# A change to a kernel

A Trainium2 kernel in raw Bass. Each change is traced through the code before it is run; then its result is given, and at the end why.

## The inputs

From the reference program:

~~~python
kernel_name = 'mk_vit_tower_cls_d2_tok_img1024_r4_cae09f'
~~~

The reference program's inputs, by name, type and shape:

~~~text
x: float32 [4, 5, 128, 128]
cls_tok: float32 [1, 1, 256]
L0_tok_W: float32 [320, 256]
L0_tok_gamma: float32 [256]
L0_attn_wq: float32 [256, 256]
L0_attn_wk_a: float32 [64, 256]
L0_attn_wk_b: float32 [256, 64]
L0_attn_wv_a: float32 [64, 256]
L0_attn_wv_b: float32 [256, 64]
L0_attn_wo: float32 [256, 256]
L0_ffn_W_r: float32 [256, 256]
L0_ffn_W_k: float32 [256, 256]
L0_ffn_W_v: float32 [256, 256]
L0_ffn_mu_r: float32 [256]
L0_ffn_mu_k: float32 [256]
L1_attn_Wq: float32 [256, 256]
L1_attn_bq: float32 [256]
L1_attn_Wk: float32 [256, 256]
L1_attn_bk: float32 [256]
L1_attn_Wv: float32 [256, 256]
L1_attn_bv: float32 [256]
L1_attn_Wo: float32 [256, 256]
L1_attn_bo: float32 [256]
L1_attn_R: float32 [16, 16]
L1_ffn_gate_w: float32 [256, 8]
L1_ffn_gate_b: float32 [8]
L1_ffn_sw1: float32 [1, 256, 512]
L1_ffn_sb1: float32 [1, 512]
L1_ffn_sw2: float32 [1, 256, 256]
L1_ffn_sb2: float32 [1, 256]
L1_ffn_rw1: float32 [8, 256, 512]
L1_ffn_rb1: float32 [8, 512]
L1_ffn_rw2: float32 [8, 256, 256]
L1_ffn_rb2: float32 [8, 256]
~~~

## The kernel

This version passes the check below. Parts that the changes do not touch are left out, as marked.

~~~python
from contextlib import ExitStack
import numpy as np
import concourse.bass as bass
from concourse import mybir
B = 4
T = 257
TP = 258
TC = 86
NC = 3
D = 256
NH = 16
HD = 16
KP = 107
NE = 8
EPS = 1e-5
F32 = mybir.dt.float32
F32R = mybir.dt.float32r
ALU = mybir.AluOpType
ACT = mybir.ActivationFunctionType
AX = mybir.AxisListType.X
W_COLS = {}
_at = 0
for _name, _n in (("lat", 2 * 128), ("q0", 2 * D), ("k0", D), ("v0", D), ("o0", 4 * D),
                  ("r", 2 * D), ("fk", 2 * D), ("fv", 2 * D),
                  ("q1", 2 * D), ("k1", 2 * D), ("v1", 2 * D), ("o1", 2 * D),
                  ("eb", D), ("gate", 2 * NE), ("sel", NE * 128)):
    W_COLS[_name] = (_at, _n)
    _at += _n
W_TOTAL = _at
EXPERT = 2 * 2 * D + 2 * D
PIECES = [("lat", "v0"), ("o0", "o0"), ("r", "fv"), ("q1", "k1"), ("v1", "o1"), ("eb", "sel")]
EARLY = 1
C_COLS = {}
_at = 0
for _name, _n in (("cos", D), ("sin", D), ("mask", 128), ("rbd", 128), ("ident", 128),
                  ("mu_r", 2), ("mu_k", 2), ("bq", 2), ("bk", 2), ("b1", 4 * (NE + 1))):
    C_COLS[_name] = (_at, _n)
    _at += _n
C_TOTAL = _at
R_COLS = {}
_at = 0
for _name, _n in (("gamma", D), ("bv", D), ("bo", D), ("gate_b", NE), ("before", NE * NE)):
    R_COLS[_name] = (_at, _n)
    _at += _n
R_TOTAL = _at
STAGGER = 6
FFN_START = 88
NORM = 2
LAG = 18
def walk():
    yield ("split", 0)
    yield ("tok", 0)
    yield ("tokn", 0)
    yield ("st", 0, 0)
    yield ("tok", 1)
    yield ("ln", 0, 0)
    yield ("xt", 0, 0)
    yield ("tokn", 1)
    yield ("st", 0, 1)
    yield ("tok", 2)
    yield ("q", 0)
    yield ("qsplit", 0)
    yield ("lat", 0)
    yield ("tokn", 2)
    yield ("st", 0, 2)
    yield ("k", 0)
    yield ("qsplit", 1)
    yield ("stk", 0)
    yield ("stk", 1)
    yield ("v", 0)
    yield ("tok", 3)
    yield ("ln", 0, 1)
    yield ("xt", 0, 1)
    yield ("tokn", 3)
    yield ("q", 1)
    yield ("qsplit", 2)
    yield ("lat", 1)
    yield ("st", 0, 3)
    yield ("k", 1)
    yield ("qsplit", 3)
    yield ("v", 1)
    yield ("stk", 2)
    def ffn(b):
        return ((("ln", 1, b),), (), (("xf", b),), (), (("mix", b),), (), (("mixl", b),), (), (("r", b),), (("fk", b),), (), (("fkl", b),), (), (),
                (("kv", b), ("st", 2, b)))
    for m in range(12 * 2 * B + LAG + 14):
        b = m // 24 + 1
        if m == 2:
            yield ("split", 1)
        if 1 < b < B:
            for at, step in ((0, ("ln", 0, b)), (1, ("xt", 0, b)), (3, ("q", b)), (3, ("qsplit", 2 * b)),
                             (4, ("lat", b)), (6, ("k", b)), (6, ("qsplit", 2 * b + 1)), (22, ("v", b))):
                if m % 24 == at:
                    yield step
        if m < 12 * 2 * B:
            yield ("p1", m // 12, m % 12)
        if m >= 13 and (m - 13) % 12 == 0 and (m - 13) // 12 < 2 * B:
            yield ("mT", (m - 13) // 12)
        k = m - LAG
        if 0 <= k < 12 * 2 * B:
            yield ("p2", k // 12, k % 12)
            if k % 12 == 11 and k // 12 + 3 < 2 * B:
                yield ("stk", k // 12 + 3)
        for t in range(NC):
            g, at = divmod(k - 5 - t, 6)
            if at == 0 and 0 <= g < 4 * B:
                yield ("pv", g // 2, g % 2, t)
        g, at = divmod(k - 7 - NORM, 6)
        if at == 0 and 0 <= g < 4 * B:
            yield ("pvn", g // 2, g % 2)
            yield ("osplit", g // 2, g % 2)
        if k >= 31 and (k - 31) % 24 == 0:
            yield ("wo", (k - 31) // 24)
            yield ("st", 1, (k - 31) // 24)
        if m in (72, 78, 84):
            yield ("split", 2 + (m - 72) // 6)
        for b in range(B - 1):
            if 0 <= m - FFN_START - 12 * b < len(ffn(b)):
                yield from ffn(b)[m - FFN_START - 12 * b]
    def layer1(b):
        return ((("ln", 2, b),), (("xt", 2, b),), (("q1", b), ("k1", b)),
                (("v1", b), ("sq", b)), (), (("ke", b), ("qe", b)), (), (("kT", b), ("z", b)),
                (("kvm", b),), (), (("zn", b), ("o", b), ("o1split", b)), (("o1l", b),), (("wo1", b), ("st", 3, b)), (),
                (("ln", 3, b),), (("xt", 3, b), ("xx", b)), (("gl", b),), (("gate", b),), (), (("cwT", b),))
    yield ("split", 5)
    for t in range(len(layer1(0)) + (B - 1) * STAGGER):
        for b in range(B):
            if 0 <= t - STAGGER * b < len(layer1(0)):
                yield from layer1(b)[t - STAGGER * b]
        if t < len(ffn(0)):
            yield from ffn(B - 1)[t]
    for n in range(3):
        yield ("split", 6 + n)
    for b in range(B):
        for e in range(NE + 1):
            yield ("expert", b, e)
            if b == 0 and e + 3 <= NE:
                yield ("split", 9 + e)
V_STEPS = {"tok", "xt", "lat", "p1", "mT", "pv", "wo", "fk", "kv", "v1", "kvm", "z", "o", "wo1", "gate", "cwT"}
A_STEPS = {"q", "k", "v", "p2", "xf", "r", "q1", "k1", "qe", "ke", "kT", "xx", "gl"}
LAST = {s for s in walk() if s[0] != "pv" or s[3] == NC - 1}
V_NO = {s: n for n, s in enumerate(s for s in walk() if s[0] in V_STEPS and s in LAST)}
A_NO = {s: n for n, s in enumerate(s for s in walk() if s[0] in A_STEPS)}
SMALL = {"lat", "mT", "pv", "gate", "cwT"}
RINGS = ([s for s in walk() if s[0] in V_STEPS | A_STEPS and s[0] not in SMALL],
         [s[0:3] for s in walk() if s[0] in SMALL and (s[0] != "pv" or s[3] == 0)])
RING_NO = {s: (ring, n) for ring in range(2) for n, s in enumerate(RINGS[ring])}
FREE_NO = {("pv",) + s[1:] if s[0] == "pvn" else s: n for n, s in enumerate(
    s for s in walk() if s[0] == "pvn" or s[0] in V_STEPS - {"pv"})}
ST_NO = {s: n for n, s in enumerate(s for s in walk() if s[0] in ("tok", "st"))}
XT_NO = {s: n for n, s in enumerate(s for s in walk() if s[0] == "xt")}
LN_NO = {s: n for n, s in enumerate(s for s in walk() if s[0] == "ln")}
def ln_before(step):
    same = [s for s in LN_NO if s[2] % 2 == step[2] % 2]
    n = same.index(step)
    return same[n - 1] if n else None
def transposed(ln):
    return ("xf", ln[2]) if ln[1] == 1 else ("xt",) + ln[1:]
def tower(nc, xp, w_tok, rows, cls_rows, consts, weights, experts, out):
    ctx = ExitStack()
    def sb(where, name, shape, dt=F32):
        return where.enter_context(nc.sbuf_tensor(name, shape, dt))
# ... lines 163 to 169 left out
    st = sb(ctx, "st", [TC, NC, 6])
# ... lines 171 to 178 left out
    X = sb(g0, "X", [TC, B, NC, D])
# ... lines 180 to 194 left out
    g1 = ExitStack()
    n_w0 = W_COLS["o0"][0]
    W0h = sb(g1, "W0h", [128, n_w0], F32R)
    W0l = sb(g1, "W0l", [128, n_w0], F32R)
    lath = sb(g1, "lath", [128, 2, TP], F32R)
    latl = sb(g1, "latl", [128, 2, TP], F32R)
    qf = sb(g1, "qf", [128, 2, 2, TP])
    wcos = sb(g1, "wcos", [128, 3, D])
    wsin = sb(g1, "wsin", [128, 3, D])
    mid0 = W_COLS["r"][0]
    n_mid = W_COLS["eb"][0] - mid0
    size1 = 2 * n_w0 + 8 * TP + 6 * D
    if size1 < 2 * n_mid:
        sb(g1, "room_mid", [128, 2 * n_mid - size1])
        size1 = 2 * n_mid
    g1.close()
    gm_ = ExitStack()
    Wmh = sb(gm_, "Wmh", [128, n_mid], F32R)
    Wml = sb(gm_, "Wml", [128, n_mid], F32R)
    if size1 > 2 * n_mid:
        sb(gm_, "room1", [128, size1 - 2 * n_mid])
    g2 = ExitStack()
    qh = sb(g2, "qh", [128, 2, 2, TP], F32R)
    ql = sb(g2, "ql", [128, 2, 2, TP], F32R)
    Qst2 = sb(g2, "Qst2", [128, 8, TP], F32R)
    Kst2 = sb(g2, "Kst2", [128, 8, TP], F32R)
    sb(g2, "pad", [128, 64])
    Vt0 = sb(g2, "Vt0", [TC, NC, NH, 32])
    g2.close()
    g3 = ExitStack()
    xf = sb(g3, "xf", [128, 2, TP + 1])
    dx = sb(g3, "dx", [128, 2, TP])
    xm = sb(g3, "xm", [128, 2, 2, TP])
    xmh = sb(g3, "xmh", [128, 2, 2, TP], F32R)
# ... lines 229 to 235 left out
    sizeA = 24 * TP + 96 + 2 * NC * D
# ... lines 237 to 240 left out
    Woh = sb(g2, "Woh", [128, 4 * D], F32R)
    Wol = sb(g2, "Wol", [128, 4 * D], F32R)
# ... lines 243 to 255 left out
    P = sb(gp_, "P", [TC, 2, 12, TP])
# ... lines 257 to 259 left out
    gp_.close()
    g2.close()
    g3 = ExitStack()
    q1f = sb(g3, "q1f", [128, 2, 2, 2, TP])
    q1s = sb(g3, "q1s", [128, 2, 2, TP])
    q1e = sb(g3, "q1e", [128, 2, 2, 2, TP])
    v1t = sb(g3, "v1t", [TC, NC, D])
    k1t = sb(g3, "k1t", [TC, NC, D])
    kvb = sb(g3, "kvb", [128, 2, 128])
    zz = sb(g3, "zz", [128, 2, TP])
    zl = sb(g3, "zl", [128, 2, TP])
    zr = sb(g3, "zr", [128, 2, TP])
    o1f = sb(g3, "o1f", [128, 2, TP])
    o1h = sb(g3, "o1h", [128, 2, 2, TP], F32R)
    o1l = sb(g3, "o1l", [128, 2, 2, TP], F32R)
    size3 = sizeA + 36 * TP + 2 * NC * D + 256
    g3.close()
    roomA.close()
    gm_.close()
    late_cols = 2 * (NE + 1 - EARLY) * EXPERT
    Wlh = sb(ctx, "Wlh", [128, NE + 1 - EARLY, EXPERT], F32R)
    Wll = sb(ctx, "Wll", [128, NE + 1 - EARLY, EXPERT], F32R)
    assert late_cols <= size1 + size3
    sb(ctx, "room2", [128, size1 + size3 - late_cols])
    Weh = sb(ctx, "Weh", [128, EARLY, EXPERT], F32R)
    Wel = sb(ctx, "Wel", [128, EARLY, EXPERT], F32R)
    n_eb = W_COLS["sel"][0] - W_COLS["eb"][0]
    Ebh = sb(ctx, "Ebh", [128, W_TOTAL - W_COLS["eb"][0]], F32R)
    Ebl = sb(ctx, "Ebl", [128, n_eb], F32R)
    XMh = sb(ctx, "XMh", [128, B, 2, TP], F32R)
    XMl = sb(ctx, "XMl", [128, B, 2, TP], F32R)
    XF = sb(ctx, "XF", [128, B, 2, TP])
    cwx = sb(ctx, "cwx", [128, B, TP], F32R)
    glf = sb(ctx, "glf", [NE, TP])
    glog = sb(ctx, "glog", [TC, NC, NE])
    gm = sb(ctx, "gm", [TC, NC])
    gs = sb(ctx, "gs", [TC, NC])
    gr = sb(ctx, "gr", [TC, NC])
    rank = sb(ctx, "rank", [TC, NC, NE])
    ge = sb(ctx, "ge", [TC, 2, NC, NE])
    gp = sb(ctx, "gp", [TC, NC, NE])
# ... lines 301 to 303 left out
    psum = [ctx.enter_context(nc.psum_tensor(f"unit{n}", [128, 2, 512], F32)) for n in range(4)]
    def unit_of(step):
        ring, n = RING_NO[step[0:3] if step[0] == "pv" else step]
        return psum[3][:, n % 2:n % 2 + 1, :] if ring else psum[n % 3]
    ACC, UP_A, UP_B, CWB = psum
    scratch = nc.dram_tensor("qk_scratch", [B, 2, 2, D, TP], F32, kind="Internal").ap()
    def sem(name):
        return ctx.enter_context(nc.semaphore(name))
# ... lines 312 to 318 left out
    w_hi, w_lo = sem("weights_high"), sem("weights_low")
    stats, rstd_ok, xn_ok = sem("stats_ready"), sem("rstd_ready"), sem("normalised")
# ... lines 321 to 329 left out
    o1_hi, o1_lo = sem("heads1_high"), sem("heads1_low")
# ... lines 331 to 341 left out
    def cc(name):
        a, n = C_COLS[name]
        return cst[:, a:a + n]
    def rr(name):
        a, n = R_COLS[name]
        return row[:, a:a + n]
    def piece(p):
        if p < len(PIECES):
            a, (z, n) = W_COLS[PIECES[p][0]][0], W_COLS[PIECES[p][1]]
            n = z + n - a
            if p == 0:
                return n, W0h[:, a:a + n], W0l[:, a:a + n], n
            if p == 1:
                return n, Woh[:, :], Wol[:, :], n
            if p < 5:
                return n, Wmh[:, a - mid0:a - mid0 + n], Wml[:, a - mid0:a - mid0 + n], n
            return n, Ebh[:, :], Ebl[:, :], n_eb
        e = p - len(PIECES)
        h, l, e = (Weh, Wel, e) if e < EARLY else (Wlh, Wll, e - EARLY)
        return EXPERT, h[:, e, :], l[:, e, :], EXPERT
    LAST_PROJ = ("v", B - 1)
    GRAM = ("wo1", B - 1)
    @block.sync
    def _(sp):
        def load_piece(p):
            if p >= 2:
                sp.wait_ge(w_lo, p - 1)
            n = piece(p)[0]
            if p < len(PIECES):
                a = W_COLS[PIECES[p][0]][0]
                src = weights[:, a:a + n]
            else:
                src = experts[p - len(PIECES)]
            sp.dma_start(stage[:, p % 2, 0:n], src).then_inc(s_stage[p % 2], 16)
        def store_qk(r):
            b, k = r // 2, r % 2
            sp.wait_ge(q_lo, r + 1)
            for part, src in ((0, qh), (1, ql)):
                sp.dma_start(scratch[b, k, part].rearrange("(c p) t -> p c t", p=128),
                             src[:, r % 2].bitcast(F32)).then_inc(s_scr[k], 16)
        def load_stacks(i):
            b, c, s = i // 2, i % 2, i % 3
            for k in range(2):
                sp.wait_ge(s_scr[k], 32 * (b + 1))
            if i >= 3:
                sp.wait_ge(a_full, A_NO["p2", i - 3, 11] + 1)
                sp.dma_start(Qst[s][96:98].bitcast(F32), Qst[s][64:66].bitcast(F32)).then_inc(s_stk[s], 16)
            for k, dst, parts in ((0, Qst, (0, 1, 0, 1)), (1, Kst, (0, 0, 1, 1))):
                for g, part in enumerate(parts):
                    src = scratch[b, k, part, 128 * c:128 * c + 128].rearrange("(h d) t -> d h t", d=HD)
                    sp.dma_start(dst[s][HD * g:HD * g + HD].bitcast(F32), src).then_inc(s_stk[s], 16)
        def move_max(i):
            sp.wait_ge(v_free, FREE_NO["mT", i] + 1)
            for part in range(2):
                sp.dma_start(Qst[i % 3][96 + part:97 + part].bitcast(F32),
                             nm[:, i % 2, part].bitcast(F32)).then_inc(s_mrow[i % 3], 16)
        sp.dma_start(wts[:, :, :], w_tok).then_inc(s_wt, 16)
        sp.dma_start(xps[:, :, 0, :], xp[:, :, 0, :]).then_inc(s_xp[0], 16)
# ... lines 400 to 408 left out
        for step in walk():
# ... lines 410 to 425 left out
    def _(pe):
        def unit(step):
            ring, n = RING_NO[step[0:3] if step[0] == "pv" else step]
            before = n - (2 if ring else 3)
            if before >= 0:
                last = RINGS[ring][before]
                if last[0] in V_STEPS:
                    pe.wait_ge(v_free, FREE_NO[last] + 1)
                else:
                    pe.wait_ge(a_free, A_NO[last] + 1)
            return unit_of(step)
        def exact(dst, lh, ll, rh, rl, first, last):
            pe.matmul(dst, lh, rh, start=first, stop=False)
            pe.matmul(dst, lh, rl, start=False, stop=False)
            return pe.matmul(dst, ll, rh, start=False, stop=last)
        def w(name, c, m=None):
            a, n = W_COLS[name]
            h, l = (W0h, W0l) if a < n_w0 else (Woh, Wol) if name == "o0" else (Wmh, Wml) if a < W_COLS["eb"][0] else (Ebh, Ebl)
            a -= 0 if a < n_w0 else n_w0 if name == "o0" else mid0 if a < W_COLS["eb"][0] else W_COLS["eb"][0]
            width = {"lat": 128, "gate": NE}.get(name, D)
            a += c * width
            if m is not None:
                a, width = a + 128 * m, 128
            return h[:, a:a + width], l[:, a:a + width]
        def tok(t):
            return slice(TC * t, TC * t + TC)
        def flat(u):
            return u[:, :, :].rearrange("p b n -> p (b n)")
        def transposes(u, src, step=None):
            for c in range(2):
                for t in range(NC):
                    ins = pe.transpose(u[:, c, tok(t)], src[:, t, 128 * c:128 * c + 128], cc("ident")[0:TC, 0:TC])
            return ins
        def token_major(u, lh, ll, name, halves=2):
            for t in range(NC):
                for c in range(halves):
                    ins = exact(flat(u)[0:TC, D * t:D * t + D], lh[:, c, tok(t)], ll[:, c, tok(t)],
                                *w(name, c), c == 0, c == halves - 1)
            return ins
        def feature_major(u, name, xh, xl, halves=2):
            for m in range(2):
                for c in range(halves):
                    ins = exact(u[:, m, 0:TP], *w(name, c, m), xh[:, c], xl[:, c], c == 0, c == halves - 1)
            return ins
        pe.wait_ge(s_wt, 16)
        for step in walk():
# ... lines 472 to 481 left out
            elif kind in ("xt", "xf"):
                s, b = step[1:] if kind == "xt" else (1, step[1])
                if LN_NO["ln", s, b] == 0:
                    pe.wait_ge(s_cst, 48)
                pe.wait_ge(xn_ok, LN_NO["ln", s, b] + 1)
                u = unit(step)
                transposes(u, xn[:, b % 2]).then_inc(v_full if kind == "xt" else a_full, 1)
            elif kind == "lat":
                b = step[1]
# ... lines 491 to 494 left out
            elif kind == "q":
                b = step[1]
                if b == 0:
                    pe.wait_ge(w_lo, 1)
                pe.wait_ge(v_free, FREE_NO["xt", 0, b] + 1)
                u = unit(step)
                feature_major(u, "q0", XTh[:, b % 2], XTl[:, b % 2]).then_inc(a_full, 1)
            elif kind == "k":
                b = step[1]
                pe.wait_ge(v_free, FREE_NO["lat", b] + 1)
                u = unit(step)
                feature_major(u, "k0", lath[:, b % 2:b % 2 + 1], latl[:, b % 2:b % 2 + 1], 1).then_inc(a_full, 1)
# ... lines 507 to 523 left out
            elif kind == "mT":
                i = step[1]
                pe.wait_ge(v_free, FREE_NO["p1", i, 11] + 1)
                u = unit(step)
                for t in range(NC):
# ... lines 529 to 540 left out
            elif kind == "pv":
                _, i, g, t = step
                b = i // 2
                pe.wait_ge(a_free, A_NO["p2", i, 6 * g + 2 * t + 1] + 1)
                u = unit(step) if t == 0 else unit_of(step)
                kn = TC - (t == NC - 1)
# ... lines 547 to 552 left out
            elif kind == "wo":
                b = step[1]
                pe.wait_ge(o_lo, 4 * b + 4)
                u = unit(step)
                token_major(u, oh, ol, "o0", 4).then_inc(v_full, 1)
            elif kind in ("r", "fk"):
                b = step[1]
# ... lines 560 to 566 left out
                else:
                    ins = feature_major(u, "fk", xmh[:, 1], xml[:, 1])
                ins.then_inc(a_full if kind == "r" else v_full, 1)
            elif kind == "kv":
                b = step[1]
# ... lines 572 to 574 left out
            elif kind in ("q1", "k1", "v1"):
                b = step[1]
                if kind == "q1":
                    if b == 0:
                        pe.wait_ge(w_lo, 5)
                    pe.wait_ge(v_free, FREE_NO["xt", 2, b] + 1)
                u = unit(step)
                if kind == "v1":
# ... lines 583 to 585 left out
            elif kind in ("qe", "ke"):
# ... lines 587 to 589 left out
                if kind == "ke":
                    pe.wait_ge(a_free, A_NO["k1", b] + 1)
                u = unit(step)
                for c in range(2):
# ... lines 594 to 596 left out
            elif kind == "kT":
                b = step[1]
                pe.wait_ge(a_free, A_NO["ke", b] + 1)
                u = unit(step)
                for t in range(NC):
# ... lines 602 to 605 left out
            elif kind == "kvm":
                b = step[1]
                pe.wait_ge(a_free, A_NO["kT", b] + 1)
                u = unit(step)
                for c in range(2):
# ... lines 611 to 615 left out
            elif kind == "z":
                b = step[1]
                pe.wait_ge(a_free, A_NO["qe", b] + 1)
                u = unit(step)
                for c in range(2):
                    ins = pe.matmul(u[:, c, 0:TP], cc("mask"), q1e[:, b % 2, 0, c], start=True, stop=True)
                ins.then_inc(v_full, 1)
            elif kind == "o":
                b = step[1]
                pe.wait_ge(v_free, FREE_NO["kvm", b] + 1)
                u = unit(step)
                for c in range(2):
                    ins = pe.matmul(u[:, c, 0:TP], kvb[:, c], q1e[:, b % 2, 0, c], start=True, stop=True)
                ins.then_inc(v_full, 1)
            elif kind == "wo1":
                b = step[1]
                pe.wait_ge(o1_lo, b + 1)
                u = unit(step)
                token_major(u, o1h[:, b % 2], o1l[:, b % 2], "o1").then_inc(v_full, 1)
            elif kind == "xx":
                b = step[1]
                pe.wait_ge(v_free, FREE_NO["wo1", b] + 1)
                u = unit(step)
                transposes(u, X[:, b]).then_inc(a_full, 1)
            elif kind == "gl":
                b = step[1]
                if b == 0:
                    pe.wait_ge(w_lo, 6)
                pe.wait_ge(v_free, FREE_NO["xt", 3, b] + 1)
                u = unit(step)
                for c in range(2):
                    ins = exact(u[0:NE, 0, 0:TP], *w("gate", c), XMh[:, b, c], XMl[:, b, c], c == 0, c == 1)
                ins.then_inc(a_full, 1)
            elif kind == "gate":
                b = step[1]
                pe.wait_ge(a_free, A_NO["gl", b] + 1)
                u = unit(step)
                for t in range(NC):
                    ins = pe.transpose(u[0:TC, 0, NE * t:NE * t + NE], glf[:, tok(t)], cc("ident")[0:NE, 0:NE])
                ins.then_inc(v_full, 1)
            elif kind == "cwT":
                b = step[1]
                pe.wait_ge(cw_ok, b + 1)
                u = unit(step)
                for t in range(NC):
                    ins = pe.transpose(u[0:NE, 0, tok(t)], cw[:, b % 2, t, :], cc("ident")[0:TC, 0:TC])
                ins.then_inc(v_full, 1)
            elif kind == "expert":
                _, b, e = step
                n = (NE + 1) * b + e
                def down(b, e):
                    n = (NE + 1) * b + e
                    wh, wl = (Weh[:, e], Wel[:, e]) if e < EARLY else (Wlh[:, e - EARLY], Wll[:, e - EARLY])
                    if e == 0:
                        if b:
                            pe.wait_ge(acc_free, b)
                        for m in range(2):
                            bias_h, bias_l = w("eb", 0, m)
                            pe.matmul(ACC[:, m, 0:TP], bias_h, cwx[:, b, :], start=True, stop=False)
                            pe.matmul(ACC[:, m, 0:TP], bias_l, cwx[:, b, :], start=False, stop=False)
                    pe.wait_ge(h_ok, n + 1)
                    for m in range(2):
                        for c in range(2):
                            a = 4 * D + D * c + 128 * m
                            ins = exact(ACC[:, m, 0:TP], wh[:, a:a + 128], wl[:, a:a + 128],
                                        ehh[:, n % 2, c], ehl[:, n % 2, c], False, e == NE and c == 1)
                    ins.then_inc(down_done, 1)
                wh, wl = (Weh[:, e], Wel[:, e]) if e < EARLY else (Wlh[:, e - EARLY], Wll[:, e - EARLY])
                if n == 0:
                    pe.wait_ge(v_free, len(V_NO))
                    pe.wait_ge(a_free, len(A_NO))
                if b == 0:
                    pe.wait_ge(w_lo, len(PIECES) + e + 1)
                for up, full, free, at in ((UP_A, ma_full, ma_free, 0), (UP_B, mb_full, mb_free, D)):
                    if n:
                        pe.wait_ge(free, n)
                    for m in range(2):
                        for c in range(2):
                            a = 2 * D * c + at + 128 * m
                            ins = exact(up[:, m, 0:TP], wh[:, a:a + 128], wl[:, a:a + 128],
                                        XMh[:, b, c], XMl[:, b, c], c == 0, c == 1)
                    ins.then_inc(full, 1)
                if e:
# ... lines 699 to 701 left out
                    a = W_COLS["sel"][0] - W_COLS["eb"][0] + 128 * (e - 1)
                    pe.matmul(CWB[:, 0, 0:TP], Ebh[:, a:a + 128], cwx[:, b, :], start=True, stop=True).then_inc(mc_full, 1)
                if n:
                    down((n - 1) // (NE + 1), (n - 1) % (NE + 1))
# ... lines 706 to 708 left out
    def _(act):
        def full(step):
            act.wait_ge(a_full, A_NO[step] + 1)
            return unit_of(step)
        def flat(u):
            return u[:, :, :].rearrange("p b n -> p (b n)")
        act.preload_act_table_set("natural_log_exp_and_others")
        act.wait_ge(s_set, 1)
        for step in walk():
            kind = step[0]
            if kind == "split":
                p = step[1]
                n, hi, _, _ = piece(p)
                act.wait_ge(s_stage[p % 2], 16 * (p // 2 + 1))
                if p == 0:
                    act.wait_ge(rot_ok, 1)
                if p == 2:
                    act.wait_ge(a_full, A_NO["v", B - 1] + 1)
                    act.wait_ge(q_lo, 2 * B)
                if p == 5:
                    act.wait_ge(v_free, FREE_NO["wo", B - 1] + 1)
                if p == len(PIECES) + EARLY:
                    act.wait_ge(v_free, FREE_NO["wo1", B - 1] + 1)
                act.activation(hi, stage[:, p % 2, 0:n], ACT.Copy).then_inc(w_hi, 1)
            elif kind in ("tok", "st"):
                n = ST_NO[step]
                act.wait_ge(stats, n + 1)
                act.activation(lnv[:, n, :], mv[:, n, :, 1], ACT.Ln, bias=eps[0:TC, :]).then_inc(lnv_ok, 1)
                act.wait_ge(lnv_ok, n + 1)
                act.activation(rst0[:, n, :], lnv[:, n, :], ACT.Exp, scale=-0.5).then_inc(rst0_ok, 1)
            elif kind == "ln":
                _, s, b = step
                n = ST_NO["st", s, b]
                if ln_before(step):
                    last = transposed(ln_before(step))
                    if last[0] == "xt":
                        act.wait_ge(v_full, V_NO[last] + 1)
                    else:
                        act.wait_ge(a_full, A_NO[last] + 1)
                act.wait_ge(rstd_ok, n + 1)
# ... lines 749 to 752 left out
            elif kind == "xt":
                _, s, b = step
                act.wait_ge(v_full, V_NO[step] + 1)
                if s == 0 and b >= 2:
                    act.wait_ge(a_full, A_NO["q", b - 2] + 1)
                    act.wait_ge(v_full, V_NO["lat", b - 2] + 1)
                if s == 2 and b >= 2:
                    act.wait_ge(v_full, V_NO["v1", b - 2] + 1)
                    act.wait_ge(a_full, A_NO["k1", b - 2] + 1)
                hi = XMh[:, b] if s == 3 else XTh[:, b % 2]
                act.activation(hi, unit_of(step)[:, :, 0:TP], ACT.Copy).then_inc(xt_hi, 1)
            elif kind == "xf":
# ... lines 765 to 768 left out
                else:
                    act.wait_ge(a_full, A_NO["p2", 5, 11] + 1)
                    act.wait_ge(s_scr[0], 32 * B)
                    act.wait_ge(s_scr[1], 32 * B)
                act.activation(xf[:, :, 1:TP + 1], u[:, :, 0:TP], ACT.Copy).then_inc(a_free, 1)
            elif kind == "pv" and step in LAST:
                _, i, g, _ = step
                q = 2 * i + g
                act.wait_ge(den_ok, q + 1)
                if q:
                    act.wait_ge(v_free, FREE_NO["pv", (q - 1) // 2, (q - 1) % 2] + 1)
                act.activation(dln[:, :], den[:, :], ACT.Ln, bias=tiny[:, :]).then_inc(ln_ok, 1)
                act.wait_ge(ln_ok, q + 1)
# ... lines 782 to 790 left out
            elif kind == "kT":
                b = step[1]
                u = full(step)
                if b:
                    act.wait_ge(v_full, V_NO["kvm", b - 1] + 1)
                act.activation(k1t[:, :, :].rearrange("p t d -> p (t d)"), flat(u)[0:TC, 0:NC * D], ACT.Copy).then_inc(a_free, 1)
            elif kind == "gl":
                b = step[1]
                u = full(step)
                if b:
                    act.wait_ge(v_full, V_NO["gate", b - 1] + 1)
                act.activation(glf[:, :], u[0:NE, 0, 0:TP], ACT.Copy).then_inc(a_free, 1)
            elif kind in ("q", "k"):
# ... lines 804 to 808 left out
            elif kind == "v":
# ... lines 810 to 813 left out
                if b >= 2:
                    act.wait_ge(v_full, V_NO["pv", 2 * b - 3, 1, NC - 1] + 1)
                for t in range(NC):
                    ins = act.activation(Vt[b % 2][:, t, :, 0:HD],
# ... lines 818 to 825 left out
            elif kind == "p2":
# ... lines 827 to 831 left out
                if i and n % 6 == 0:
                    act.wait_ge(v_full, V_NO["pv", i - 1, g, NC - 1] + 1)
                k = 2 * n - 12 * g
                act.activation(P[:, g, k:k + 2, :], u[0:TC, :, 0:TP], ACT.Exp, scale=HD ** -0.5).then_inc(a_free, 1)
            elif kind == "osplit":
                _, i, g = step
                q = 2 * i + g
                act.wait_ge(v_free, FREE_NO["pv", i, g] + 1)
                if q % 4 == 0 and q:
                    act.wait_ge(v_full, V_NO["wo", i // 2 - 1] + 1)
                act.activation(oh[:, q % 4, :], of[:, q % 2, :], ACT.Copy).then_inc(o_hi, 1)
            elif kind == "mix":
                b = step[1]
                act.wait_ge(mix_ok, b + 1)
                if b:
                    act.wait_ge(v_full, V_NO["fk", b - 1] + 1)
                act.activation(xmh[:, :, :, :].rearrange("p a c t -> p (a c t)"),
                               xm[:, :, :, :].rearrange("p a c t -> p (a c t)"), ACT.Copy).then_inc(mix_hi, 1)
            elif kind == "r":
                b = step[1]
                u = full(step)
                if b:
                    act.wait_ge(v_free, FREE_NO["kv", b - 1] + 1)
                else:
                    act.wait_ge(v_full, V_NO["pv", 5, 1, NC - 1] + 1)
                act.activation(er[:, :, :].rearrange("p t d -> p (t d)"), flat(u)[0:TC, 0:NC * D],
                               ACT.Sigmoid).then_inc(a_free, 1)
                act.preload_act_table_set("natural_log_exp_and_others")
            elif kind == "fk":
                b = step[1]
                act.wait_ge(v_free, FREE_NO[step] + 1)
                if b:
                    act.wait_ge(v_full, V_NO["kv", b - 1] + 1)
                act.activation(kah[:, :, :], ka[:, :, :], ACT.Copy).then_inc(ka_hi, 1)
            elif kind in ("q1", "k1"):
                b, n = step[1], int(kind == "k1")
                u = full(step)
                if b:
                    act.wait_ge(a_full, A_NO["qe", b - 1] + 1)
                for c in range(2):
                    bias = cc("bk" if n else "bq")[:, c:c + 1]
# ... lines 873 to 875 left out
            elif kind in ("qe", "ke"):
                b, n = step[1], int(kind == "ke")
                u = full(step)
                if b >= 2:
                    act.wait_ge(v_full, V_NO["o" if n == 0 else "kvm", b - 2] + 1)
                act.activation(q1e[:, b % 2, n], u[:, :, 0:TP], ACT.Exp).then_inc(a_free, 1)
            elif kind == "o1split":
                b = step[1]
                act.wait_ge(v_free, FREE_NO["o", b] + 1)
                if b >= 2:
                    act.wait_ge(v_full, V_NO["wo1", b - 2] + 1)
                act.activation(o1h[:, b % 2], o1f[:, :, :], ACT.Copy).then_inc(o1_hi, 1)
            elif kind == "xx":
# ... lines 889 to 895 left out
            elif kind == "expert":
                _, b, e = step
                n = (NE + 1) * b + e
                if n == 0:
                    act.wait_ge(v_full, len(V_NO))
                    act.wait_ge(a_full, len(A_NO))
                act.wait_ge(ma_full, n + 1)
                if n >= 2:
# ... lines 904 to 909 left out
    def _(pool):
# ... lines 911 to 929 left out
        for step in walk():
# ... lines 931 to 978 left out
            elif kind == "sq":
                b = step[1]
                pool.wait_ge(xn_ok, LN_NO["ln", 2, b] + 1)
                pool.tensor_tensor(X[:, b], X[:, b], rr("bo").unsqueeze(1).broadcast_to([TC, NC, D]),
                                   ALU.add).then_inc(bo_ok, 1)
    @block.vector
    def _(dve):
        steps = [0]
        def link(ins):
            steps[0] += 1
            ins.then_inc(dve_step, 1)
            dve.wait_ge(dve_step, steps[0])
        def full(step):
            dve.wait_ge(v_full, V_NO[step] + 1)
            return unit_of(step)
        def flat(u):
            return u[:, :, :].rearrange("p b n -> p (b n)")
        def statistics(src, n):
            for t in range(NC):
                ins = dve.bn_stats(st[:, t, :], src[:, t])
            link(ins)
            for t in range(NC):
                ins = dve.bn_aggr(mv[:, n, t, :], st[:, t, :])
            ins.then_inc(stats, 1)
            dve.wait_ge(stats, n + 1)
        def split(hi, lo, src, semaphore):
            link(dve.tensor_copy(hi, src))
            dve.tensor_tensor(lo, src, hi.bitcast(F32), ALU.subtract).then_inc(semaphore, 1)
        def finish(b):
            dve.wait_ge(down_done, (NE + 1) * (b + 1))
            if b >= 2:
                dve.wait_ge(s_out[b % 2], 16 * (b // 2))
            dve.tensor_tensor(outb[:, b % 2], ACC[:, :, 0:TP], XF[:, b], ALU.add).then_inc(acc_free, 1)
# ... lines 1012 to 1025 left out
        for step in walk():
# ... lines 1027 to 1059 left out
            elif kind == "p1":
                _, i, n = step
                u = full(step)
                if n == 0 and i >= 2:
                    dve.wait_ge(v_full, V_NO["mT", i - 2] + 1)
                a = 2 * (n % 4)
                dve.tensor_reduce(mx[:, i % 2, n // 4, a:a + 2], u[0:TC, :, 0:T], AX, ALU.max).then_inc(v_free, 1)
# ... lines 1067 to 1078 left out
            elif kind == "pvn":
# ... lines 1080 to 1086 left out
                dve.scalar_tensor_tensor(of[:, q % 2, :], u[:, 0, 0:TP], -1.0, dre[:, :], ALU.mult,
                                         ALU.mult).then_inc(v_free, 1)
                dve.wait_ge(v_free, FREE_NO["pv", i, g] + 1)
            elif kind in ("wo", "wo1"):
                b = step[1]
# ... lines 1092 to 1097 left out
            elif kind == "mix":
                b = step[1]
                dve.wait_ge(a_free, A_NO["xf", b] + 1)
                if b == 0:
                    link(dve.memset(xf[:, :, 0:1], 0.0))
# ... lines 1103 to 1129 left out
            elif kind == "o1l":
                b = step[1]
                dve.wait_ge(o1_hi, b + 1)
                dve.tensor_tensor(o1l[:, b % 2], o1f[:, :, :], o1h[:, b % 2].bitcast(F32), ALU.subtract).then_inc(o1_lo, 1)
            elif kind == "kv":
                b = step[1]
# ... lines 1136 to 1142 left out
            elif kind == "v1":
                b = step[1]
                u = full(step)
                if b:
                    dve.wait_ge(v_full, V_NO["kvm", b - 1] + 1)
                dve.tensor_tensor(v1t[:, :, :], flat(u)[0:TC, 0:NC * D].rearrange("p (t d) -> p t d", d=D),
                                  rr("bv").unsqueeze(1).broadcast_to([TC, NC, D]), ALU.add).then_inc(v_free, 1)
# ... lines 1150 to 1173 left out
            elif kind == "gate":
# ... lines 1175 to 1180 left out
                if b:
                    dve.wait_ge(v_free, FREE_NO["gate", b - 1] + 1)
                link(dve.tensor_tensor(gp[:, :, :], lg, rr("gate_b").unsqueeze(1).broadcast_to(bc), ALU.add))
                link(dve.tensor_reduce(gm[:, :], gp[:, :, :], AX, ALU.max))
# ... lines 1185 to 1188 left out
            elif kind == "cwT":
                b = step[1]
                bc, b4 = [TC, NC, NE], [TC, NC, NE, NE]
                dve.wait_ge(ge_ok, b + 1)
                dve.wait_ge(v_free, FREE_NO["gate", b] + 1)
                link(dve.tensor_reduce(gs[:, :], ge[:, b % 2], AX, ALU.add))
                link(dve.reciprocal(gr[:, :], gs[:, :]))
# ... lines 1196 to 1241 left out
    def halves(a):
        a = np.asarray(a)
        return np.concatenate([a[0:128], a[128:256]], axis=1)
# ... lines 1245 to 1252 left out
    def put(name, a):
        at, n = W_COLS[name]
        assert a.shape[1] == n
        pack[0:a.shape[0], at:at + n] = a
# ... lines 1257 to 1261 left out
    o0 = np.zeros((4, 4, 32, D), f)
    o0[:, :, 0:HD] = w["L0_attn_wo"].T.reshape(4, 4, HD, D)
    put("o0", o0.reshape(4, 128, D).transpose(1, 0, 2).reshape(128, 4 * D))
    for name, key in (("r", "L0_ffn_W_r"), ("fk", "L0_ffn_W_k"), ("fv", "L0_ffn_W_v"), ("q1", "L1_attn_Wq"),
                      ("k1", "L1_attn_Wk"), ("v1", "L1_attn_Wv"), ("o1", "L1_attn_Wo")):
        put(name, halves(w[key].T))
    eb = np.zeros((128, D), f)
    eb[0:NE] = eb[64:64 + NE] = w["L1_ffn_rb2"]
    eb[32] = w["L1_ffn_sb2"][0]
# ... lines 1271 to 1284 left out
    def const(name, a):
        at, n = C_COLS[name]
        con[:, at:at + n] = np.asarray(a).reshape(128, n)
# ... lines 1288 to 1299 left out
    for name, key in (("mu_r", "L0_ffn_mu_r"), ("mu_k", "L0_ffn_mu_k"), ("bq", "L1_attn_bq"), ("bk", "L1_attn_bk")):
# ... lines 1301 to 1303 left out
    before = (np.arange(NE)[None, :] < np.arange(NE)[:, None]).astype(f)
    for name, a in (("gamma", w["L0_tok_gamma"]), ("bv", w["L1_attn_bv"]), ("bo", w["L1_attn_bo"]),
                    ("gate_b", w["L1_ffn_gate_b"]), ("before", before)):
        at, n = R_COLS[name]
# ... lines 1308 to 1312 left out
def kernel(x, cls_tok, **w):
    import concourse.bacc as bacc
    from concourse.bass_utils import run_bass_kernel_spmd
    nc = bacc.Bacc("TRN2", target_bir_lowering=False, num_devices=1)
    arrays = _layout(x, cls_tok, w)
    args = [nc.dram_tensor(name, a.shape, F32, kind="ExternalInput").ap() for name, a in arrays.items()]
    out = nc.dram_tensor("tower_out", (B, D, TP), F32, kind="ExternalOutput").ap()
    tower(nc, *args, out)
    got = run_bass_kernel_spmd(nc, [arrays], core_ids=[0]).results[0]["tower_out"]
    return np.ascontiguousarray(got.transpose(0, 2, 1)[:, 0:T, :])
~~~

## The check

Each version is built for the chip and then run in the instruction-level simulator with its race detector on. The run must end, and the outputs must be finite and agree with the reference within bounds. A version can fail by a data race, a semaphore race, a deadlock, NaN or inf, wrong values, a read of memory that it has not written, or a refusal by the build. The simulator fills memory that was never written with NaN and refuses most reads of bytes that still belong to an earlier tile.

## Change 1, to the kernel above

~~~diff
--- before.py
+++ after.py
@@ -29,7 +29,6 @@
 W_TOTAL = _at
 EXPERT = 2 * 2 * D + 2 * D
 PIECES = [("lat", "v0"), ("o0", "o0"), ("r", "fv"), ("q1", "k1"), ("v1", "o1"), ("eb", "sel")]
-EARLY = 1
 C_COLS = {}
 _at = 0
 for _name, _n in (("cos", D), ("sin", D), ("mask", 128), ("rbd", 128), ("ident", 128),
@@ -129,13 +128,13 @@
                 yield from layer1(b)[t - STAGGER * b]
         if t < len(ffn(0)):
             yield from ffn(B - 1)[t]
-    for n in range(3):
-        yield ("split", 6 + n)
+        if t >= 16 and t % 4 == 0 and t <= 28:
+            yield ("split", 6 + (t - 16) // 4)
     for b in range(B):
         for e in range(NE + 1):
             yield ("expert", b, e)
-            if b == 0 and e + 3 <= NE:
-                yield ("split", 9 + e)
+            if b == 0 and e + 4 <= NE:
+                yield ("split", 10 + e)
 V_STEPS = {"tok", "xt", "lat", "p1", "mT", "pv", "wo", "fk", "kv", "v1", "kvm", "z", "o", "wo1", "gate", "cwT"}
 A_STEPS = {"q", "k", "v", "p2", "xf", "r", "q1", "k1", "qe", "ke", "kT", "xx", "gl"}
 LAST = {s for s in walk() if s[0] != "pv" or s[3] == NC - 1}
@@ -209,8 +208,12 @@
         size1 = 2 * n_mid
     g1.close()
     gm_ = ExitStack()
-    Wmh = sb(gm_, "Wmh", [128, n_mid], F32R)
-    Wml = sb(gm_, "Wml", [128, n_mid], F32R)
+    at_q1 = W_COLS["q1"][0]
+    n_f, n_1 = at_q1 - mid0, W_COLS["eb"][0] - at_q1
+    Wfh = sb(gm_, "Wfh", [128, n_f], F32R)
+    Wfl = sb(gm_, "Wfl", [128, n_f], F32R)
+    Wqh = sb(gm_, "Wqh", [128, n_1], F32R)
+    Wql = sb(gm_, "Wql", [128, n_1], F32R)
     if size1 > 2 * n_mid:
         sb(gm_, "room1", [128, size1 - 2 * n_mid])
     g2 = ExitStack()
@@ -276,13 +279,21 @@
     g3.close()
     roomA.close()
     gm_.close()
-    late_cols = 2 * (NE + 1 - EARLY) * EXPERT
-    Wlh = sb(ctx, "Wlh", [128, NE + 1 - EARLY, EXPERT], F32R)
-    Wll = sb(ctx, "Wll", [128, NE + 1 - EARLY, EXPERT], F32R)
-    assert late_cols <= size1 + size3
-    sb(ctx, "room2", [128, size1 + size3 - late_cols])
-    Weh = sb(ctx, "Weh", [128, EARLY, EXPERT], F32R)
-    Wel = sb(ctx, "Wel", [128, EARLY, EXPERT], F32R)
+    def parts(n):
+        for _ in range(n):
+            part.append(sb(ctx, f"We{len(part)}", [128, EXPERT], F32R))
+    part = []
+    assert n_f == EXPERT
+    parts(2)
+    n = (size1 - 2 * n_f + sizeA - 4 * EXPERT) // EXPERT
+    parts(n)
+    sb(ctx, "room_a", [128, size1 - 2 * n_f + sizeA - (n + 4) * EXPERT])
+    parts(4)
+    parts(2 * NE - 6 - n)
+    sb(ctx, "room_b", [128, size3 - sizeA - (2 * NE - 6 - n) * EXPERT])
+    order = [0, 1] + list(range(2 + n, 6 + n)) + list(range(2, 2 + n)) + list(range(6 + n, 2 * NE))
+    We = [(sb(ctx, "Wsh", [128, EXPERT], F32R), sb(ctx, "Wsl", [128, EXPERT], F32R))]
+    We += [(part[order[2 * e]], part[order[2 * e + 1]]) for e in range(NE)]
     n_eb = W_COLS["sel"][0] - W_COLS["eb"][0]
     Ebh = sb(ctx, "Ebh", [128, W_TOTAL - W_COLS["eb"][0]], F32R)
     Ebl = sb(ctx, "Ebl", [128, n_eb], F32R)
@@ -354,11 +365,12 @@
             if p == 1:
                 return n, Woh[:, :], Wol[:, :], n
             if p < 5:
-                return n, Wmh[:, a - mid0:a - mid0 + n], Wml[:, a - mid0:a - mid0 + n], n
+                if p == 2:
+                    return n, Wfh[:, a - mid0:a - mid0 + n], Wfl[:, a - mid0:a - mid0 + n], n
+                return n, Wqh[:, a - at_q1:a - at_q1 + n], Wql[:, a - at_q1:a - at_q1 + n], n
             return n, Ebh[:, :], Ebl[:, :], n_eb
-        e = p - len(PIECES)
-        h, l, e = (Weh, Wel, e) if e < EARLY else (Wlh, Wll, e - EARLY)
-        return EXPERT, h[:, e, :], l[:, e, :], EXPERT
+        h, l = We[p - len(PIECES)]
+        return EXPERT, h[:, :], l[:, :], EXPERT
     LAST_PROJ = ("v", B - 1)
     GRAM = ("wo1", B - 1)
     @block.sync
@@ -440,8 +452,10 @@
             return pe.matmul(dst, ll, rh, start=False, stop=last)
         def w(name, c, m=None):
             a, n = W_COLS[name]
-            h, l = (W0h, W0l) if a < n_w0 else (Woh, Wol) if name == "o0" else (Wmh, Wml) if a < W_COLS["eb"][0] else (Ebh, Ebl)
-            a -= 0 if a < n_w0 else n_w0 if name == "o0" else mid0 if a < W_COLS["eb"][0] else W_COLS["eb"][0]
+            for h, l, start in ((Ebh, Ebl, W_COLS["eb"][0]), (Wqh, Wql, at_q1), (Wfh, Wfl, mid0), (Woh, Wol, n_w0), (W0h, W0l, 0)):
+                if a >= start:
+                    break
+            a -= start
             width = {"lat": 128, "gate": NE}.get(name, D)
             a += c * width
             if m is not None:
@@ -665,7 +679,7 @@
                 n = (NE + 1) * b + e
                 def down(b, e):
                     n = (NE + 1) * b + e
-                    wh, wl = (Weh[:, e], Wel[:, e]) if e < EARLY else (Wlh[:, e - EARLY], Wll[:, e - EARLY])
+                    wh, wl = We[e]
                     if e == 0:
                         if b:
                             pe.wait_ge(acc_free, b)
@@ -680,7 +694,7 @@
                             ins = exact(ACC[:, m, 0:TP], wh[:, a:a + 128], wl[:, a:a + 128],
                                         ehh[:, n % 2, c], ehl[:, n % 2, c], False, e == NE and c == 1)
                     ins.then_inc(down_done, 1)
-                wh, wl = (Weh[:, e], Wel[:, e]) if e < EARLY else (Wlh[:, e - EARLY], Wll[:, e - EARLY])
+                wh, wl = We[e]
                 if n == 0:
                     pe.wait_ge(v_free, len(V_NO))
                     pe.wait_ge(a_free, len(A_NO))
@@ -727,7 +741,9 @@
                     act.wait_ge(q_lo, 2 * B)
                 if p == 5:
                     act.wait_ge(v_free, FREE_NO["wo", B - 1] + 1)
-                if p == len(PIECES) + EARLY:
+                if p == len(PIECES) + 1:
+                    act.wait_ge(stats, ST_NO["st", 2, B - 1] + 1)
+                if p == len(PIECES) + 4:
                     act.wait_ge(v_free, FREE_NO["wo1", B - 1] + 1)
                 act.activation(hi, stage[:, p % 2, 0:n], ACT.Copy).then_inc(w_hi, 1)
             elif kind in ("tok", "st"):
~~~

### Trace

1. Hunks in order.
- `EARLY` is removed.
- `walk()`: splits 6, 7, 8, 9 move into the layer-1 loop at t = 16, 20, 24, 28. Splits 10 to 14 follow experts 0 to 4 of b = 0.
- `Wmh`/`Wml` become `Wfh`/`Wfl` (`n_f`) and `Wqh`/`Wql` (`n_1`).
- `Wlh`/`Wll`/`Weh`/`Wel` become sixteen parts plus `Wsh`/`Wsl`, paired in `We`.
- `piece()` and `w()` pick the new names.
- PE's expert and `down` use `We[e]`.
- ACT: piece 7 waits on `stats`; the `wo1` wait moves from piece 7 to piece 10.

2. Columns. lat 0, q0 256, k0 768, v0 1024, o0 1280, r 2304, fk 2816, fv 3328, q1 3840, k1 4352, v1 4864, o1 5376, eb 5888, gate 6144, sel 6160, total 7184. So `mid0` = 2304, `at_q1` = 3840, `n_f` = 1536 and `n_1` = 2048. `EXPERT` = 1536, so `assert n_f == EXPERT` holds.

3. Sizes in fp32 columns. `size1` starts as 2560 + 2064 + 1536 = 6160 and is raised to 7168. `sizeA` = 6192 + 96 + 1536 = 7824. `size3` = 7824 + 9288 + 1536 + 256 = 18904. The four middle tensors fill 0 to 7168: Wf 0-3072, Wq 3072-7168. `room1` is not made. Region A is 7168-14992, and the layer-1 group `q1f` to `o1l` starts at 14992 by this arithmetic.

4. Parts. Parts 0,1 cover 0-3072. n = (7168 - 3072 + 7824 - 6144) // 1536 = 5776 // 1536 = 3, so parts 2-4 cover 3072-7680. `room_a` is 11920 - 10752 = 1168 wide, to 8848. Parts 5-8 cover 8848-14992. The next call makes 16 - 6 - 3 = 7, parts 9-15, to 25744. `room_b` = 11080 - 10752 = 328, to 26072 = `size1 + size3`. The total equals the old one, and `Wsh` sits where `Weh` sat. No growth, no negative shape.

5. Pairs. `order` = [0,1] + [5,6,7,8] + [2,3,4] + [9..15], sixteen entries, each once. Expert 1 has parts 0,1; expert 2 has 5,6; expert 3 has 7,8; expert 4 has 2,3; expert 5 has 4,9; experts 6 to 8 have 10-15. No two share bytes.

6. Is every piece split once? 0 to 5 are unchanged and 6 to 9 come from t = 16, 20, 24, 28. The loop runs 20 + 18 = 38 trips, so all four occur. `e + 4 <= NE` gives e = 0..4, pieces 10..14. Fifteen pieces in ascending order, so `w_lo >= len(PIECES) + e + 1` still means piece 6 + e.

7. Can expert e wait for a split behind it? PE at expert 4 needs piece 10, issued after expert (0,0) on ACT. Expert 8 needs piece 14, after expert (0,4). Each split precedes its user in the walk. `load_piece(p)` waits for `w_lo >= p - 1`, which needs piece p - 2 only. The sync engine's call sites are left out, but the walk order of splits stays monotone.

8. Piece 7 writes 0-3072 (Wf) at t = 20. Last readers of r, fk, fv are for b = 3. `ffn(B-1)` has 15 entries, so `("kv", 3)` and `("st", 2, 3)` fall at t = 14. PE reads fv, then raises `v_full`; DVE consumes that unit; `statistics` of st(2,3) then raises `stats`. ACT waits for `stats >= ST_NO["st", 2, B - 1] + 1`. Does the count permit an earlier pass? `statistics` adds one per step in walk order and waits for it, so the value means that step. ACT already met it at its own `st` at t = 14, so it cannot block. The Skill page on PSUM calls the VectorE queue strict FIFO, though completion needs a wait; st(2,3) reads the X that kv writes. The deciding lines of kv (1136 to 1142) are left out, but that link is a dependency of the original.

9. Pieces 8 and 9 write 8848-14992 at t = 24 and 28 without a wait of their own. ACT passed the piece 7 wait earlier. Who lives in region A? The layer-0 `qh`, `ql`, `Qst2`, `Kst2`, `Vt0`, then the FFN group from `xf` on. FFN(3) ends with kv(3), whose DVE instructions take `er` and PE's result. PE reads `xmh` and `kah` before that. Layer-1 tensors begin at 14992, the exact end of part 8. The low halves follow `w_hi`, by the scheme in which PE reads only after `w_lo`; the Pool lines for them are left out.

10. Piece 10 writes 3072-6144 (Wq) and waits for `FREE_NO["wo1", B - 1] + 1`. The last reader of q1..o1 is wo1(3), at t = 18 + 12 = 30. DVE frees it after PE finished. Piece 11 uses part 4, 6144-7680, and part 9, 14992-16528, over `q1f`; pieces 12 to 14 go over the rest. Every `q1e`, `zz`, `o1h`, `o1l` use feeds wo1(3) or precedes it, and ACT executes these splits after piece 10.

11. Piece 6 now writes `Wsh` at t = 16, while layer 1 is live. Does anything live reach past column 26072? The layer-1 group sums to 36 * 258 + 1792 = 11080, ending exactly there. `zz`, `zl`, `zr`, `o1f` are 2064 bytes each; if the allocator rounded to 32 bytes, `o1l` would overhang by 64 bytes and o1l(1) at t = 17 would meet `Wsh`. The Trainium skill does not say how tensors are rounded, and no printed line shows rounding. Layer-0 tensors such as `P` may reach there, but piece 5 waits for `wo` of B - 1 and ACT passes that first. The rounding point stays a residual risk.

12. Early Wf/Wq writes. Pieces 2, 3, 4 at m = 72, 78, 84 cover the same 0-7168 union as before. Piece 2 waits for v(B-1) and `q_lo >= 2 * B`, and the others follow on ACT.

13. `w()` picks: "r", "fk", "fv" at 2304, 2816, 3328 give Wf, start 2304. "q1" at 3840 gives Wq at 0; "o1" at 5376 gives 1536 + up to 512 = 2048, in bounds. "o0" gives Woh, "v0" W0h, "eb" and "gate" Ebh. `piece(3)` starts at 0 with n = 1024, `piece(4)` at 1024 with n = 1024; `piece(2)` n = 1536 fills Wf.

14. `down` slices `wh[:, a:a + 128]` with a up to 1024 + 256 + 128 = 1408, ending 1536. The up slices reach 512 + 256 + 128 + 128 = 1024. Both fit [128, 1536], F32R as before. ACT Copy to SBUF and matmul operands are legal as before.

15. Weighing. No wait was lost: piece 7 gained `stats`, and pieces 10 up keep the `wo1` wait. The riskiest new access is ACT and Pool writing parts 5 to 8 during layer 1, closed by `act.wait_ge(stats, ST_NO["st", 2, B - 1] + 1)` and by part 8 ending at 14992. What stays open is possible allocator rounding next to `Wsh`, which would show as a data race. The forecast is a pass.

Verdict before the run: it passes the check (chance of passing: 77 in 100).

### Result

The version failed with a data race.

~~~text
RaceCondition: Single-core race (core 0)
WRITE(o1l) without proper synchronization with prior op WRITE(Wsh) which is Activation instruction #311, but this WRITE is only synchronized with Activation instructions through #310.
Prior Instruction I-4499 : ACT Activation wait:S[stage_in0]>=64 out=[dt.float32r@Wsh_set:[[1536, 128], [1, 1536]]] in=[dt.float32@stage_set:[[3072, 128], [1, 1536]], 0, 1, 0] func=ActivationFunctionType.Copy  update:S[weights_high]++1
Current Instruction I-5925 : DVE TensorTensor wait:S[heads1_high]>=2 out=[dt.float32r@o1l_set+516:[[1032, 128], [1, 516]]] in=[dt.float32@o1f_set:[[516, 128], [1, 516]], dt.float32@o1h_set+516:[[1032, 128], [1, 516]]] op=AluOpType.subtract  update:S[heads1_low]++1
~~~

## Trying a fix

Step 11 found this fault. The message has `o1l` at +516, for b = 1, written over `Wsh` after ACT #311, and the step's 64 bytes are the overlap. A repair must remove the rounding; packing the four 2064-byte tensors as one 8256-byte tensor does so without growing SBUF.

~~~diff
--- before.py
+++ after.py
@@ -270,8 +270,6 @@
     k1t = sb(g3, "k1t", [TC, NC, D])
     kvb = sb(g3, "kvb", [128, 2, 128])
-    zz = sb(g3, "zz", [128, 2, TP])
-    zl = sb(g3, "zl", [128, 2, TP])
-    zr = sb(g3, "zr", [128, 2, TP])
-    o1f = sb(g3, "o1f", [128, 2, TP])
+    z4 = sb(g3, "z4", [128, 4, 2, TP])
+    zz, zl, zr, o1f = (z4[:, j] for j in range(4))
     o1h = sb(g3, "o1h", [128, 2, 2, TP], F32R)
     o1l = sb(g3, "o1l", [128, 2, 2, TP], F32R)
~~~

8256 bytes is 258 times 32, and every other tensor of the layer-1 group is also a multiple of 32, so `o1l` should end exactly where `Wsh` starts. The four names become access patterns, whose left-out uses likely only slice them. The larger risk is a race hidden behind this one: pieces 7 to 9 in regions whose left-out readers cannot be checked. A pass is likely. Chance of passing: 80 in 100.

The patched version passed the check.

The run confirms that packing `zz`, `zl`, `zr` and `o1f` ends the overlap; the patched version was not run on a chip. It cures the fault by layout, adds no wait and keeps the early split 6, but leaves no slack before `Wsh`. Removing the rounding was not the only repair: wider room in front of `Wsh` would also serve. No printed line shows the rounding to 32 bytes; it is inferred from the message and from the pass of a patch that changes only this layout. That the left-out uses of the four names only slice them was a guess, which the build and run bear out.

## Why change 1 failed

The deciding rule, from the message and the code, is that two tensors may share bytes only if, on those bytes, each write of one is ordered against every access of the other. Before the change the same overlap reached `Weh`, but split 6 followed the layer-1 loop. ACT had by then passed `gl` of b = 3, whose matmuls wait for `FREE_NO["xt", 3, b] + 1`, behind `wo1` and so behind the last `o1l`.

A chip would be harmed (not run): under the 64-byte arithmetic, `o1l` of b = 3, at t = 29, overwrites the first 16 columns of `Wsh` before its expert matmuls.

The trace in hindsight. Step 11 reached the place, with the right size and the right pair at t = 17, then left it as "a residual risk" because no line showed rounding. The arithmetic already showed zero slack at 26072 and four tensors that are not multiples of 32 bytes, so rounding to 32 bytes had to overlap. The `pad` tensor and the `96` in `sizeA` hint at hand-made slack, which `size3` lacks for the layer-1 group.

Step 15 said "No wait was lost". Piece 6 never had an explicit wait, but its place after the loop put it behind `gl` of b = 3, and the move to t = 16 dropped that order. The step also called the writes to parts 5 to 8 the riskiest new access, while the access that raced was piece 6 into `Wsh`. Pieces 7 to 9 also lost the `wo1` wait that stood at piece 7; the patched version passed without it. Step 4 noted "The total equals the old one", but the old total was safe only through that order. Asking what ordered `Weh` against `o1l` before the change would have shown it.

To carry over. When a load is moved earlier among hand-overlaid SBUF groups, sum the neighbouring group in allocated bytes, rounding included, and ask whether the old position in the program was what hid an overlap at a boundary without slack.
